# A change to a kernel

A Trainium2 kernel in raw Bass. Each change is traced through the code before it is run; then its result is given, and at the end why.

## The inputs

From the reference program:

~~~python
kernel_name = 'mk_adj_ffn_d1_adj_r2_904bc1'
~~~

The reference program's inputs, by name, type and shape:

~~~text
x: float32 [128, 128, 128]
adj: bool [128, 128, 128]
L0_gnn_W: float32 [128, 128]
L0_gnn_att_src: float32 [1, 4, 1, 32]
L0_gnn_att_dst: float32 [1, 4, 1, 32]
L0_ffn_ln1_w: float32 [128]
L0_ffn_ln2_w: float32 [128]
L0_ffn_wq: float32 [128, 128]
L0_ffn_wk: float32 [64, 128]
L0_ffn_wv: float32 [64, 128]
L0_ffn_wo: float32 [128, 128]
L0_ffn_router_w: float32 [8, 128]
L0_ffn_w1: float32 [8, 341, 128]
L0_ffn_w2: float32 [8, 128, 341]
L0_ffn_w3: float32 [8, 341, 128]
~~~

## The kernel

This version passes the check below. Parts that the changes do not touch are left out, as marked.

~~~python
from contextlib import ExitStack
import numpy as np
import concourse.bass as bass
from concourse import mybir
from concourse.alu_op_type import AluOpType as ALU
F32 = mybir.dt.float32
BF16 = mybir.dt.bfloat16
U8 = mybir.dt.uint8
U32 = mybir.dt.uint32
I32 = mybir.dt.int32
ACT = mybir.ActivationFunctionType
# ... lines 12 to 22 stand in the diff
NT = 2 * B + NE
TOK = B * L
# ... lines 25 to 27 left out
NW = NT // RING
NSMALL = 3 * NE + 1 + 2 * GB
# ... lines 30 to 49 stand in the diff
    small[:, 0:NE] = np.arange(NE)
    small[:, NE:2 * NE] = region
    small[:, 2 * NE] = p
    token = p[:, None] + np.arange(GB)[None] * L
    small[:, 3 * NE + 1:NSMALL] = np.tile(token - GB * L, (1, 2))
    small[:, NSMALL:NSMALL + GB * NE] = (token[:, :, None] + region).reshape(128, -1)
    small[:, NSMALL + GB * NE:] = np.tile(region - L, GB)
    e = np.arange(NE, dtype=np.float32)
    queue = np.zeros((128, 9 + NE * NE + NT16 * NE), np.float32)
# ... lines 59 to 68 stand in the diff
        def sb(name, shape, dt=F32):
            return ctx.enter_context(nc.sbuf_tensor(name, shape, dt))
        def sem(name):
            return ctx.enter_context(nc.semaphore(name))
        def two(name, shape, dt=F32):
            return [sb(f"{name}{i}", shape, dt) for i in range(2)]
# ... lines 75 to 78 left out
        ident = sb("ident", [128, 128])
        identb = sb("identb", [128, 128], BF16)
        tmp_f = sb("tmp_f", [128, 2, 128])
# ... lines 82 to 88 stand in the diff
        expno, region0, partno = small[:, 0:NE], small[:, NE:2 * NE], small[:, 2 * NE:2 * NE + 1]
        queue = sb("queue", [128, 9 + NE * NE + NT16 * NE])
        upto = queue[:, 9:9 + NE * NE].rearrange("p (a b) -> p a b", a=NE)
        tileno = queue[:, 9 + NE * NE:].rearrange("p (j e) -> p j e", e=NE)
        ln1c = sb("ln1c", [C, 1])
        ln2c = sb("ln2c", [C, 1])
        half = sb("half", [128, 2, GB])
        w_oc = sb("w_oc", [C, C])
# ... lines 97 to 104 stand in the diff
        w3_s = sb("w3_s", [C, NE, HID])
        w2_s = sb("w2_s", [128, NE, 3, C])
        xs = two("xs", [L, GB, C])
        adj8 = two("adj8", [L, GB, L], U8)
        mask = sb("mask", [L, GB, L], BF16)
# ... lines 110 to 131 stand in the diff
        fT, bs = sb("fT", [C, GB, L]), two("bs", [L, GB, C])
        lg, mx8, ix8 = sb("lg", [L, GB, NE]), sb("mx8", [L, GB, 8]), sb("ix8", [L, GB, 8], U32)
# ... lines 134 to 155 left out
        xT, sg, hu, hsT = two("xT", [C, 128]), two("sg", [128, HID]), two("hu", [128, HID]), two("hsT", [128, 3, 128])
        hg, ln2h = two("hg", [128, HID]), sb("ln2h", [C, 1])
        bank = [ctx.enter_context(nc.psum_tensor(f"bank{i}", [128, 512], F32)) for i in range(8)]
# ... lines 159 to 167 stand in the diff
        zs turn_dve turn_pool turn_pe turn_sp""".split()
        names += [f"{n}{r}" for n in ("xq",) for r in range(RING)]
# ... lines 170 to 178 stand in the diff
            def body(g, p, on):
                shifted = {"M": steps(g + 1, 1 - p), "B": steps(g - 1, 1 - p)}
                now = steps(g, p)
                for step in ORDER:
# ... lines 183 to 199 left out
            body(NG, 0, "ATE")
# ... lines 201 to 207 stand in the diff
        def nth_last(w, r):
# ... lines 209 to 212 left out
        def _(sp):
# ... lines 214 to 221 stand in the diff
            sp.dma_start(rout[:, 0:NE], router).then_inc(S["ld_c"], 16)
            for h in range(NH):
                sp.dma_start(att[h * HD:(h + 1) * HD, h:h + 1], att_src[h]).then_inc(S["ld_c"], 16)
                sp.dma_start(att[h * HD:(h + 1) * HD, NH + h:NH + h + 1], att_dst[h]).then_inc(S["ld_c"], 16)
            assert len(loads) + 1 + 2 * NH == NCONST
            def steps(g, p):
# ... lines 228 to 234 stand in the diff
                    if isinstance(n, int) and n == 1:
                        sp.dma_start(w1_s[:], w1).then_inc(S["ld_w"], 16)
                        sp.dma_start(w3_s[:], w3).then_inc(S["ld_w"], 16)
                        for c, (o, m) in enumerate(HC):
                            sp.dma_start(w2_s[0:m, :, c, :], w2[:, o:o + m, :].rearrange("e p c -> p e c")).then_inc(S["ld_w"], 16)
# ... lines 240 to 243 left out
                def load_tile(r):
# ... lines 245 to 256 left out
                    if is_last(w):
                        n = nth_last(w, r)
                        row = sp.value_load(rowi[0:1, n:n + 1], min_val=0, max_val=(NE * REGION - 1) * L)
                        src = routed[bass.ds(row, L), :]
                    else:
                        tile = sp.value_load(tri[p][0:1, r:r + 1], min_val=0, max_val=NE * REGION - 1)
                        src = by_tile[bass.ds(tile, 1)].rearrange("a p c -> p (a c)")
# ... lines 264 to 266 left out
                return {"nx": nx, "f": f, "l": load_tile}
            phase1(sp, steps)
            sp.wait_ge(S["bst0"], 16 * (NG // 2))
            sp.wait_ge(S["bst1"], 16 * (NG // 2))
            sp.wait_ge(S["zs"], 16 * NT)
        @block.gpsimd
        def _(pool):
# ... lines 274 to 288 stand in the diff
                    n, q = g + 1, 1 - p
                    pool.wait_ge(S[f"al{q}"], (n - q) * 8 + 16)
                    if late(n, 1):
                        pool.wait_ge(S["P_ps"], 4 * n)
                    pool.sem_inc(S["turn_pool"], 1)
                    pool.tensor_scalar(mask[:], adj8[q][:], BIG, -BIG, ALU.mult, ALU.add).then_inc(S["mask"], 1)
# ... lines 295 to 297 left out
                    pool.tensor_tensor(rstd[:], ve_g[:], half[:, 0, :], ALU.pow).then_inc(S["rstd"], 1)
                def na():
# ... lines 300 to 302 left out
                    pool.tensor_tensor(rr[:], va[:], half[:], ALU.pow).then_inc(S["norm_a"], 1)
                def ms_():
# ... lines 305 to 308 left out
                    pool.tensor_tensor(r3[:], ve_t[:], half[:, 0, :], ALU.pow).then_inc(S["r3"], 1)
                    if late(t, 2):
# ... lines 311 to 322 stand in the diff
                        pool.wait_ge(S["fx1"], t + 1)
                        pool.sem_inc(S["turn_pool"], 1)
                    pool.indirect_dma_start(routed, bass.IndirectOffsetOnAxis(slot[p][:, i:i + 1], 0),
                                            fx[i // GB][p][:, i % GB, :], None).then_inc(S[f"sc{p}"], 16)
# ... lines 327 to 332 left out
                def scatter(r):
# ... lines 334 to 342 left out
                    if late(k, 1):
# ... lines 344 to 360 stand in the diff
                        act.wait_ge(S["P_ps"], 4 * g)
                    act.activation(xnT[:].rearrange("c b l -> c (b l)"), g2[:], ACT.Copy).then_inc(S["xnT"], 1)
# ... lines 363 to 369 stand in the diff
                    if late(g, 1):
# ... lines 371 to 392 stand in the diff
                        act.wait_ge(S["ve_t"], t)
                        act.wait_ge(S["sq"], t)
                    for j in range(GB):
                        last = act.activation(sq[:, j, :], x2[:, j, :], ACT.Square, accum_out=ms[:, j:j + 1])
                    last.then_inc(S["sq"], 1)
                def f_():
# ... lines 399 to 404 left out
                    for j in range(GB):
                        last = act.activation(fx[1][p][:, j, 0:C], x2[:, j, :], ACT.Copy, scale=r3[:, j:j + 1])
                    last.then_inc(S["fx1"], 1)
                def lg_():
                    act.wait_ge(S["route"], ROUTE * t + 10)
                    act.activation(e8[:], d8[:], ACT.Exp).then_inc(S["e8"], 1)
                def exp1(j):
# ... lines 412 to 426 stand in the diff
                    if late(g, 1) or j >= 2:
                        act.wait_ge(S["pv1"], 4 * g + j - 1)
                    act.activation(pT1[j % 2][:].rearrange("c b l -> c (b l)"), g2[:], ACT.Copy).then_inc(S["pT1"], 1)
                def out2(j):
                    act.wait_ge(S["pT2_ps"], 4 * a + j + 1)
# ... lines 432 to 437 stand in the diff
                        act.activation(w1_s[:], w1_s[:], ACT.Copy, scale=ln2c[:]).then_inc(S["wscale"], 1)
                        act.activation(w3_s[:], w3_s[:], ACT.Copy, scale=ln2h[:]).then_inc(S["wscale"], 1)
                k8 = (g - 4) * RING
                def gate(r):
# ... lines 442 to 444 left out
                    act.activation(sg[r % 2][:], h1_p[:, 0:HID], ACT.Tanh, scale=0.5).then_inc(S["sg"], 1)
                def out_h(r):
                    act.wait_ge(S["htr"], k8 + r + 1)
                    if late(k8, 1) or r >= 2:
# ... lines 449 to 457 stand in the diff
        def _(dve):
            dve.wait_ge(S["ld_c"], 16 * NCONST)
# ... lines 460 to 466 left out
            dve.tensor_scalar(ln2h[:], ln2c[:], 0.5, None, ALU.mult)
            dve.memset(dend[:], 0.0)
# ... lines 469 to 481 stand in the diff
                def link(ins, last=True):
                    n_route[0] += 1
                    ins.then_inc(S["route"], 1)
                    if last:
                        dve.wait_ge(S["route"], ROUTE * t + n_route[0])
                def nx():
# ... lines 488 to 494 left out
                    for j in range(GB):
                        dve.wait_ge(S["st_g"], 4 * n + j + 1)
                        dve.sem_inc(S["turn_dve"], 1)
                        dve.bn_aggr(mv_g[:, j, :], st_g[:, j, :]).then_inc(S["mv_g"], 1)
# ... lines 499 to 505 stand in the diff
                    for j in range(GB):
                        dve.bn_stats(st_a[:, j, :], x1[pa][:, j, :]).then_inc(S["st_a"], 1)
                    for j in range(GB):
                        dve.wait_ge(S["st_a"], 4 * a + j + 1)
# ... lines 510 to 514 left out
                    dve.tensor_scalar(va[:, 1, :], v, 1.0 + EPS_RMS, EPS_RMS * EPS_LN, ALU.mult, ALU.add).then_inc(S["va"], 1)
                def xn_():
# ... lines 517 to 522 left out
                def hN_():
# ... lines 524 to 533 left out
                def wo_():
# ... lines 535 to 540 left out
                def ms_():
# ... lines 542 to 545 left out
                def f_():
                    dve.wait_ge(S["r3"], t + 1)
                    if late(t, 2):
                        dve.wait_ge(S[f"sc{p}"], 64 * (t - p))
# ... lines 550 to 588 stand in the diff
                        dve.wait_ge(S["e1"], 4 * g + j - 1)
                    u = ub[j % 2]
                    dve.scalar_tensor_tensor(out=u[:].rearrange("p h l -> p (h l)"), in0=tb[:].rearrange("p h l -> p (h l)"), scalar=0.2,
                                             in1=tb[:].rearrange("p h l -> p (h l)"), op0=ALU.mult, op1=ALU.max).then_inc(S["u"], 1)
# ... lines 593 to 595 left out
                    dve.tensor_reduce(nm1[:, j, :], u[:], AX.X, ALU.max, negate=True).then_inc(S["m1"], 1)
                def max2(j):
                    dve.wait_ge(S["s_ps"], 4 * a + j + 1)
                    if late(a, 1) and j == 0:
# ... lines 600 to 619 stand in the diff
                    dve.sem_inc(S["turn_dve"], 1)
                    for j in range(GB):
                        link(dve.max(mx8[:, j, :], lg[:, j, :]), j == GB - 1)
# ... lines 623 to 645 left out
                def route2():
# ... lines 647 to 688 left out
                def tab():
# ... lines 690 to 715 left out
                def out_x(r):
# ... lines 717 to 720 left out
                def gate(r):
# ... lines 722 to 726 left out
                def gated(r):
# ... lines 728 to 732 left out
                def weigh(r):
# ... lines 734 to 736 left out
                    if is_last(g - 4):
                        n = nth_last(g - 4, r)
# ... lines 739 to 753 stand in the diff
                return last
# ... lines 755 to 768 stand in the diff
                    if late(a, 1):
                        pe.wait_ge(S["y"], 4 * a)
                    flip(a1, hN).then_inc(S["hT_ps"], 1)
                def wo_():
                    pe.wait_ge(S["yT"], t + 1)
                    for j in range(GB):
                        last = pe.matmul(t2[:, j * C:(j + 1) * C], yT[:, j, :], wo_s[:], start=True, stop=True)
                    last.then_inc(S["wo_ps"], 1)
                def h_():
# ... lines 778 to 780 left out
                    w = NH * (HD + 1)
                    for j in range(GB):
# ... lines 783 to 806 stand in the diff
                        pe.wait_ge(S["hE"], 2 * g + 1)
                    else:
                        pe.wait_ge(S["t"], 4 * g + j)
                    ps = g0
                    pe.matmul(ps[:].rearrange("p (h l) -> p h l", h=NH), identb[:],
                              mask[:, j, :].unsqueeze(1).broadcast_to([L, NH, L]), start=True, stop=False)
                    for h in range(NH):
                        last = pe.matmul(ps[:, h * L:(h + 1) * L], wd[:, h, :], xnT[:, j, :], start=False, stop=h == NH - 1)
                    last.then_inc(S["P_ps"], 1)
                def score2(j):
                    if j == 0:
# ... lines 818 to 824 stand in the diff
                              causal[:].unsqueeze(1).broadcast_to([L, NH, L]), start=True, stop=False)
                    pe.matmul(a0[:], qT[:, j, :], kbd[:, j].rearrange("c h l -> c (h l)"), start=False, stop=True).then_inc(S["s_ps"], 1)
# ... lines 827 to 833 stand in the diff
                def probs2(j):
# ... lines 835 to 854 stand in the diff
                    flip(t2, fx[0][p]).then_inc(S["fT_ps"], 1)
                def lg_():
                    pe.wait_ge(S["fT"], t + 1)
                    for j in range(GB):
                        last = pe.matmul(t2[:, j * 128:(j + 1) * 128], fT[:, j, :], rout[:], start=True, stop=True)
                    last.then_inc(S["lg_ps"], 1)
                def rank():
                    pe.wait_ge(S["route"], ROUTE * t + 13)
                    for j in range(GB + 1):
                        o = t2[:, j * NE:(j + 1) * NE]
                        if j < GB:
                            last = pe.matmul(o, before[:], ohb[:, j, :], start=True, stop=j == 0)
                        for i in range(j):
                            last = pe.matmul(o, onesb[:], ohb[:, i, :], start=j == GB and i == 0, stop=i == j - 1)
# ... lines 869 to 895 left out
                def turn_h(r):
# ... lines 897 to 899 left out
                    for c, (o, n) in enumerate(HC):
                        last = pe.transpose(hs_p[0:n, c * 128:(c + 1) * 128], hu[r % 2][:, o:o + n], ident[:])
                    last.then_inc(S["htr"], 1)
                def down(r):
                    e = expert(r)
                    pe.wait_ge(S["hsT"], k8 + r + 1)
                    for c, (o, n) in enumerate(HC):
# ... lines 907 to 913 stand in the diff
def kernel(**inputs):
    import concourse.bacc as bacc
# ... lines 916 to 933 stand in the diff
    }
    arrays = {"in_" + k: np.ascontiguousarray(v) for k, v in arrays.items()}
    nc = bacc.Bacc("TRN2", target_bir_lowering=False, num_devices=1)
    args = [nc.dram_tensor(k, v.shape, mybir.dt.from_np(v.dtype), kind="ExternalInput").ap() for k, v in arrays.items()]
# ... lines 938 to 941 left out
~~~

## The check

Each version is built for the chip and then run in the instruction-level simulator with its race detector on. The run must end, and the outputs must be finite and agree with the reference within bounds. A version can fail by a data race, a semaphore race, a deadlock, NaN or inf, wrong values, a read of memory that it has not written, or a refusal by the build. The simulator fills memory that was never written with NaN and refuses most reads of bytes that still belong to an earlier tile.

## Change 1, to the kernel above

~~~diff
--- before.py
+++ after.py
@@ -12,11 +12,13 @@
 AX = mybir.AxisListType
 B, L, C = 128, 128, 128
 NH, HD = 4, 32
+NKV = NH // 2
+QK = (NH + NKV) * HD
+QKV = QK + NKV * HD
 NE, HID = 8, 341
 GB = 4
 NG = B // GB
-GW, HW = HD + 2, HD + 1
-SKEW = HD - 1
+GW = HD + 1
 HC = [(0, 128), (128, 128), (256, HID - 256)]
 ROW = C + 2
 REGION = B + 1
@@ -30,20 +32,19 @@
 SKIP = float(2 ** 20)
 EPS_LN, EPS_RMS, EPS_TOP = 1e-5, 1e-6, 1e-9
 ROUTE = 28
-ORDER = """T.yT G.xn A.hN E.l.0 E.l.1 E.x.0 G.h E.u.0 E.g.0 E.l.2 G.p1.0 E.t.0 E.x.1 A.q E.u.1 T.wo E.g.1 G.p1.1 E.x.2 T.ms E.s.0 A.kr E.d.0 A.k E.u.2 G.o1.0
-E.t.1 A.v E.s.1 T.f E.s.2 A.kk E.l.3 E.g.2 E.d.1 T.sc.0 G.p1.2 G.v1.0 E.x.3 A.s2.0 E.t.2 T.lg G.o1.1 E.u.3 T.sc.1 A.o2.0 E.d.2 G.v1.1 A.s2.1 E.x.4
-E.g.3 T.sc.2 A.v2.0 T.rank E.l.4 T.sc.3 G.o1.2 E.u.4 E.t.3 A.s2.2 E.s.3 A.o2.1 E.x.5 E.g.4 E.d.3 E.l.5 E.l.6 N.nx E.u.5 T.sc.4 E.t.4 G.p1.3 E.x.6
-A.s2.3 A.v2.1 G.v1.2 E.g.5 E.d.4 T.sc.5 E.u.6 E.s.4 E.t.5 T.sc.6 A.o2.2 T.tab E.d.5 E.g.6 E.x.7 G.o1.3 A.v2.2 G.v1.3 E.t.6 E.u.7 E.g.7 T.sc.7 E.d.6
-M.na E.s.5 A.o2.3 E.t.7 A.v2.3 E.d.7 E.s.6 E.l.7 E.s.7""".split()
+ORDER = """T.yT G.xn A.hN E.l.0 E.l.1 E.x.0 G.h E.u.0 E.g.0 E.l.2 G.p1.0 E.t.0 E.x.1 A.q E.u.1 T.wo E.g.1 G.p1.1 E.x.2 T.ms E.s.0 E.d.0 A.v A.k E.u.2 G.o1.0
+E.t.1 E.s.1 T.f E.s.2 A.kk E.l.3 E.g.2 E.d.1 T.sc.0 G.p1.2 G.v1.0 E.x.3 A.s2.0 E.t.2 T.lg G.o1.1 E.u.3 T.sc.1 A.o2.0 E.d.2 G.v1.1 A.s2.1 E.x.4 E.g.3
+T.sc.2 A.v2.0 T.rank E.l.4 T.sc.3 G.o1.2 E.u.4 E.t.3 A.s2.2 E.s.3 A.o2.1 E.x.5 E.g.4 E.d.3 E.l.5 E.l.6 N.nx E.u.5 T.sc.4 E.t.4 G.p1.3 E.x.6 A.s2.3
+A.v2.1 G.v1.2 E.g.5 E.d.4 T.sc.5 E.u.6 E.s.4 E.t.5 T.sc.6 A.o2.2 T.tab E.d.5 E.g.6 E.x.7 G.o1.3 A.v2.2 G.v1.3 G.ot E.t.6 E.u.7 E.g.7 T.sc.7 E.d.6 M.na
+E.s.5 A.o2.3 E.t.7 A.v2.3 A.rb E.d.7 E.s.6 E.l.7 E.s.7""".split()
 def tables():
     inv = (1.0 / 10000.0 ** (np.arange(0, HD, 2, dtype=np.float32) / HD)).astype(np.float32)
     fr = np.outer(np.arange(L, dtype=np.float32), inv)
     emb = np.concatenate([fr, fr], -1)
-    cos, sin = np.cos(emb).T.astype(np.float32), np.sin(emb).T.astype(np.float32)
-    sin = np.concatenate([-sin[:HD // 2], sin[HD // 2:]])
-    cos, sin = np.tile(cos, (NH, 1)), np.tile(sin, (NH, 1))
+    cos, sin = np.cos(emb).astype(np.float32), np.sin(emb).astype(np.float32)
+    sin = np.concatenate([-sin[:, :HD // 2], sin[:, HD // 2:]], 1)
     scale = np.float32(1.0) / np.sqrt(np.float32(HD))
-    rope = np.stack([cos * scale, sin * scale, cos, sin], 1).astype(np.float32)
+    rope = np.stack([np.concatenate([v * scale] * NH + [v] * NKV, 1) for v in (cos, sin)], 1).astype(np.float32)
     p = np.arange(128, dtype=np.float32)
     small = np.zeros((128, NSMALL + 2 * GB * NE), np.float32)
     region = np.arange(NE) * REGION * L + L
@@ -59,10 +60,10 @@
     queue[:, 0:9] = np.arange(9) * REGION + 1
     queue[:, 9:9 + NE * NE] = (e[None] <= e[:, None]).reshape(-1)
     queue[:, 9 + NE * NE:] = np.repeat(np.arange(NT16), NE)
-    return {"rope": rope.reshape(128, 4 * L), "queue": queue, "ident": np.eye(128, dtype=np.float32),
+    return {"rope": rope.reshape(128, 2 * QK), "queue": queue, "ident": np.eye(128, dtype=np.float32),
             "causal": np.where(np.tril(np.ones((L, L), bool)), 0.0, -BIG).astype(np.float32),
             "before": (p[:, None] < p[None]).astype(np.float32), "small": small}
-def gnn_moe_block(nc, x, adj, W, WT, att_src, att_dst, ln1, ln2, wq, wqr, wk, wkr, wv, wo, router,
+def gnn_moe_block(nc, x, adj, W, WT, att_src, att_dst, ln1, ln2, wqkv, wo, router,
                   w1, w3, w2, rope_h, ident_h, causal_h, before_h, small_h, queue_h, out):
     ctx = ExitStack()
     with ctx:
@@ -82,7 +83,7 @@
         causal = sb("causal", [128, 128], BF16)
         before = sb("before", [128, 128], BF16)
         onesb = sb("onesb", [128, 128], BF16)
-        rope = sb("rope", [128, 4, L])
+        rope = sb("rope", [128, 2, QK])
         small = sb("small", [128, NSMALL + 2 * GB * NE])
         tok_reg = small[:, NSMALL:NSMALL + GB * NE].rearrange("p (b e) -> p b e", e=NE)
         fore = small[:, NSMALL + GB * NE:].rearrange("p (b e) -> p b e", e=NE)
@@ -97,8 +98,7 @@
         att = sb("att", [C, 2 * NH])
         wh = sb("wh", [C, NH, HD + 1])
         wd = sb("wd", [C, NH, L])
-        projw = sb("projw", [C, 4, C])
-        wv_s = sb("wv_s", [C, C])
+        projw = sb("projw", [C, QKV])
         wo_s = sb("wo_s", [C, C])
         rout = sb("rout", [C, 128])
         w1_s = sb("w1_s", [C, NE, HID])
@@ -110,22 +110,24 @@
         st_g, mv_g = sb("st_g", [L, GB, 6]), sb("mv_g", [L, GB, 2])
         ve_g, rstd = sb("ve_g", [L, GB]), sb("rstd", [L, GB])
         xn, xnT = sb("xn", [L, GB, C]), sb("xnT", [C, GB, L])
-        hE = sb("hE", [L, GB, NH * GW + 1])
+        hE = sb("hE", [L, GB, NH, GW])
         tb, ub = sb("tb", [L, NH, L]), two("ub", [L, NH, L])
         nm1 = sb("nm1", [L, GB, NH])
         p1, pT1 = two("p1", [L, NH, L]), two("pT1", [L, NH, L])
-        ri1, og = sb("ri1", [L, GB, NH]), sb("og", [L, GB, C])
+        sum1, ri1 = sb("sum1", [L, GB, NH]), sb("ri1", [L, GB, NH])
+        ogT, og = sb("ogT", [C, GB, L]), sb("og", [L, GB, C])
         x1 = two("x1", [L, GB, C])
         st_a, mv_a = sb("st_a", [L, GB, 6]), sb("mv_a", [L, GB, 2])
         va, rr = sb("va", [L, 2, GB]), sb("rr", [L, 2, GB])
         z, hN, hT = two("z", [L, GB, C]), sb("hN", [L, GB, C]), sb("hT", [C, GB, L])
-        qa, qb, qT = sb("qa", [C, GB, L]), sb("qb", [C, GB, L]), sb("qT", [C, GB, L])
-        ka, kb, kk = sb("ka", [C, GB, L]), sb("kb", [C, GB, L]), sb("kk", [C, GB, L])
+        qc, qs, qk = sb("qc", [L, GB, QK]), sb("qs", [L, GB, QK]), sb("qk", [L, GB, QK])
+        qT = sb("qT", [C, GB, L])
         kbd = sb("kbd", [C, GB, NH, L])
-        vE = sb("vE", [L, GB, NH * HW + 2])
+        vE = sb("vE", [L, GB, NKV * HD])
         nm2 = sb("nm2", [L, GB, NH])
         p2, pT2 = two("p2", [L, NH, L]), two("pT2", [L, NH, L])
-        ri2, y = sb("ri2", [L, GB, NH]), two("y", [L, GB, C])
+        sum2, ri2 = sb("sum2", [L, GB, NH]), sb("ri2_", [L, GB, NH])
+        riE, yU = two("riE", [L, GB, C]), two("yU", [C, GB, L])
         yT, x2, sq = sb("yT", [C, GB, L]), sb("x2", [L, GB, C]), sb("sq", [L, GB, C])
         ms, ve_t, r3 = sb("ms", [L, GB]), sb("ve_t", [L, GB]), sb("r3", [L, GB])
         fx = [two(f"fx{k}", [L, GB, ROW]) for k in range(2)]
@@ -159,9 +161,10 @@
         g0, g2, a0, a1, t2, m0, m1, m2 = bank
         gp = [g0, g2]
         x_p, h1_p, h3_p, hs_p, y_p = m0, m0, m1, m2, m2
+        by_two = [ps[:].rearrange("p (b n) -> p b n", b=2) for ps in (a0, a1)]
         names = """ld_c ld_w prep0 prep prep_ps half_ ready wscale xl0 xl1 al0 al1
-        mask st_g mv_g ve_g rstd xn xnT_ps xnT hp_ps hE P_ps t u m1 e1 pT1_ps pT1 pv1 ri1 og x1
-        st_a mv_a va norm_a z hN hT_ps hT proj qa qb qT ka kb kk kd kp vE s_ps m2 e2
+        mask st_g mv_g ve_g rstd xn xnT_ps xnT hp_ps hE P_ps t u m1 e1 pT1_ps pT1 pv1 ogT og_ps ri1 riE og x1
+        st_a mv_a va norm_a z hN hT_ps hT proj qc qs qk qT_ps kT_ps qT kd kp vE s_ps m2 e2
         pT2_ps pT2 pv2 ri2 y yT_ps yT wo_ps x2 sq ve_t r3 fx fx1 fT_ps fT lg_ps route e8 onehot
         rank_ps base bst0 bst1 sc0 sc1 pad padsc tabw table
         last xtr xT h1 h3 htr sg hg hu hsT yp ys
@@ -170,9 +173,6 @@
         TABLE = 14
         S = {n: sem("s_" + n) for n in names}
         block = ctx.enter_context(nc.Block())
-        def heads(ps, at, n):
-            a = ps[:, 0:1]
-            return bass.AP(a.tensor, a.offset + at, [a.ap[0], [128 + SKEW, NH], [1, n]])
         def late(v, k):
             return not isinstance(v, int) or v >= k
         def phase1(eng, steps):
@@ -201,7 +201,7 @@
             body(NG + 1, 1, "TE")
             for w in range(NW - 3, NW):
                 body(w + 4, w % 2, "E")
-        NCONST = 17 + 2 * NH
+        NCONST = 13 + 2 * NH
         by_tile = routed.rearrange("(n p) c -> n p c", p=L)
         def is_last(w):
             return isinstance(w, int) and w >= NW - 2
@@ -214,8 +214,7 @@
             loads = [(ident[:], ident_h), (tmp_f[:, 0, :], causal_h), (tmp_f[:, 1, :], before_h),
                      (small[:], small_h), (queue[:], queue_h), (rope[:].rearrange("p a b -> p (a b)"), rope_h),
                      (ln1c[:], ln1.rearrange("(c a) -> c a", a=1)), (ln2c[:], ln2.rearrange("(c a) -> c a", a=1)),
-                     (w_oc[:], W), (wv_s[:], wv), (wo_s[:], wo), (wh[:, :, 0:HD], WT.rearrange("c (h d) -> c h d", h=NH))]
-            loads += [(projw[:, i, :], s) for i, s in enumerate((wq, wqr, wk, wkr))]
+                     (w_oc[:], W), (projw[:], wqkv), (wo_s[:], wo), (wh[:, :, 0:HD], WT.rearrange("c (h d) -> c h d", h=NH))]
             for d, s in loads:
                 sp.dma_start(d, s).then_inc(S["ld_c"], 16)
             sp.wait_ge(S["prep0"], 2)
@@ -228,7 +227,7 @@
                 def nx():
                     n, q = g + 1, 1 - p
                     if late(n, 2):
-                        sp.wait_ge(S["x1"], 4 * (n - 1))
+                        sp.wait_ge(S["x1"], n - 1)
                         sp.wait_ge(S["mask"], n - 1)
                     sp.dma_start(xs[q][:], x[bass.ds(n * GB, GB)].rearrange("b l c -> l b c")).then_inc(S[f"xl{q}"], 16)
                     sp.dma_start(adj8[q][:], adj[bass.ds(n * GB, GB)].rearrange("b l c -> l b c")).then_inc(S[f"al{q}"], 16)
@@ -274,15 +273,13 @@
             pool.memset(att[:], 0.0).then_inc(S["prep0"], 1)
             pool.memset(rout[:], 0.0).then_inc(S["prep0"], 1)
             pool.memset(half[:], -0.5).then_inc(S["half_"], 1)
-            pool.memset(hE[:], 1.0).then_inc(S["ready"], 0 + 1)
             pool.memset(padx[:], 0.0).then_inc(S["prep0"], 1)
             pool.wait_ge(S["prep0"], 3)
             pool.iota(padx[:, :, C].bitcast(I32), pattern=[[L, GB]], base=0,
                       channel_multiplier=1).then_inc(S["ready"], 1)
-            pool.memset(vE[:], 1.0).then_inc(S["ready"], 1)
             pool.memset(kbd[:], 0.0).then_inc(S["ready"], 1)
             pool.wait_ge(S["half_"], 1)
-            pool.wait_ge(S["ready"], 4)
+            pool.wait_ge(S["ready"], 2)
             def steps(g, p):
                 a, t = g - 1, g - 2
                 def nx():
@@ -311,12 +308,12 @@
                         pool.wait_ge(S[f"bst{p}"], 8 * (t - p))
                     pool.wait_ge(S["x2"], t + 1)
                     pool.tensor_tensor(bs[p][:], x1[p][:], x2[:], ALU.add).then_inc(S["base"], 1)
-                def v1(j):
-                    pool.wait_ge(S["og"], 4 * g + j + 1)
-                    if j == 0 and late(g, 2):
+                def ot():
+                    pool.wait_ge(S["og"], g + 1)
+                    if late(g, 2):
                         pool.wait_ge(S["hN"], 4 * (g - 1))
                         pool.wait_ge(S["base"], g - 1)
-                    pool.tensor_tensor(x1[p][:, j, :], xs[p][:, j, :], og[:, j, :], ALU.add).then_inc(S["x1"], 1)
+                    pool.tensor_tensor(x1[p][:], xs[p][:], og[:], ALU.add).then_inc(S["x1"], 1)
                 def sc(i):
                     if i == 0:
                         pool.wait_ge(S["route"], ROUTE * t + ROUTE)
@@ -344,17 +341,12 @@
                         pool.wait_ge(S["zs"], 16 * k)
                     pool.indirect_dma_start(out_rows, bass.IndirectOffsetOnAxis(xt[r][:, C:C + 1].bitcast(I32), 0),
                                             ys[r][:], None, compute_op=ALU.add).then_inc(S["zs"], 16)
-                return {"nx": nx, "na": na, "ms": ms_, "v1": v1, "sc": sc, "s": scatter}
+                return {"nx": nx, "na": na, "ms": ms_, "ot": ot, "sc": sc, "s": scatter}
             phase1(pool, steps)
         @block.scalar
         def _(act):
             def steps(g, p):
-                a, t = g - 1, g - 2
-                def yT_():
-                    act.wait_ge(S["yT_ps"], t + 1)
-                    if late(t, 1):
-                        act.wait_ge(S["wo_ps"], t)
-                    act.activation(yT[:].rearrange("c b l -> c (b l)"), t2[:], ACT.Copy).then_inc(S["yT"], 1)
+                a, t, pa = g - 1, g - 2, 1 - p
                 def xn_():
                     act.wait_ge(S["xnT_ps"], g + 1)
                     if late(g, 1):
@@ -363,7 +355,7 @@
                 def hN_():
                     act.wait_ge(S["hT_ps"], a + 1)
                     if late(a, 1):
-                        act.wait_ge(S["proj"], 5 * a)
+                        act.wait_ge(S["proj"], 2 * a)
                     act.activation(hT[:].rearrange("c b l -> c (b l)"), a1[:], ACT.Copy).then_inc(S["hT"], 1)
                 def h():
                     act.wait_ge(S["hp_ps"], g + 1)
@@ -371,22 +363,24 @@
                         act.wait_ge(S["pv1"], 4 * g)
                         act.wait_ge(S["t"], 4 * g)
                     for i in range(2):
-                        act.activation(hE[:, 2 * i:2 * i + 2, 0:NH * GW].rearrange("p b (h w) -> p b h w", w=GW)[:, :, :, 0:HD + 1],
-                                       gp[i][:, 0:2 * NH * (HD + 1)].rearrange("p (b h w) -> p b h w", b=2, h=NH),
-                                       ACT.Copy).then_inc(S["hE"], 1)
+                        act.activation(hE[:, 2 * i:2 * i + 2].rearrange("p b h w -> p (b h w)"),
+                                       gp[i][:, 0:2 * NH * GW], ACT.Copy).then_inc(S["hE"], 1)
                 def v():
-                    act.wait_ge(S["proj"], 5 * a + 5)
+                    act.wait_ge(S["proj"], 2 * a + 2)
                     if late(a, 1):
                         act.wait_ge(S["pv2"], 4 * a)
-                    act.activation(vE[:, :, 0:NH * HW].rearrange("p b (h w) -> p b h w", w=HW)[:, :, :, 0:HD],
-                                   a0[:].rearrange("p (b h w) -> p b h w", b=GB, h=NH), ACT.Copy).then_inc(S["vE"], 1)
+                    for i in range(2):
+                        last = act.activation(vE[:, 2 * i:2 * i + 2, :], by_two[i][:, :, QK:QKV], ACT.Copy)
+                    last.then_inc(S["vE"], 1)
                 def kk_():
-                    act.wait_ge(S["kk"], a + 1)
+                    act.wait_ge(S["qT_ps"], a + 1)
                     if late(a, 1):
                         act.wait_ge(S["s_ps"], 4 * a)
+                    act.activation(qT[:].rearrange("c b l -> c (b l)"), a0[:], ACT.Copy).then_inc(S["qT"], 1)
+                    act.wait_ge(S["kT_ps"], a + 1)
                     for h in (2, 3):
-                        o = slice(h * HD, (h + 1) * HD)
-                        act.activation(kbd[o, :, h, :], kk[o, :, :], ACT.Copy).then_inc(S["kp"], 1)
+                        o, kv = slice(h * HD, (h + 1) * HD), slice(h % NKV * HD, (h % NKV + 1) * HD)
+                        act.activation(kbd[o, :, h, :], a1[kv, :].rearrange("c (b l) -> c b l", b=GB), ACT.Copy).then_inc(S["kp"], 1)
                 def wo_():
                     act.wait_ge(S["x2"], t + 1)
                     if late(t, 1):
@@ -412,15 +406,21 @@
                     act.wait_ge(S["m1"], 4 * g + j + 1)
                     if late(g, 1) or j >= 2:
                         act.wait_ge(S["pT1_ps"], 4 * g + j - 1)
+                    if late(g, 1) and j == 0:
+                        act.wait_ge(S["ri1"], g)
                     for h in range(NH):
-                        last = act.activation(p1[j % 2][:, h, :], ub[j % 2][:, h, :], ACT.Exp, bias=nm1[:, j, h:h + 1])
+                        last = act.activation(p1[j % 2][:, h, :], ub[j % 2][:, h, :], ACT.Exp, bias=nm1[:, j, h:h + 1],
+                                              accum_out=sum1[:, j, h:h + 1])
                     last.then_inc(S["e1"], 1)
                 def exp2(j):
                     act.wait_ge(S["m2"], 4 * a + j + 1)
                     if late(a, 1) or j >= 2:
                         act.wait_ge(S["pT2_ps"], 4 * a + j - 1)
+                    if late(a, 1) and j == 0:
+                        act.wait_ge(S["ri2"], a)
                     for h in range(NH):
-                        last = act.activation(p2[j % 2][:, h, :], a0[:, h * L:(h + 1) * L], ACT.Exp, bias=nm2[:, j, h:h + 1])
+                        last = act.activation(p2[j % 2][:, h, :], a0[:, h * L:(h + 1) * L], ACT.Exp, bias=nm2[:, j, h:h + 1],
+                                              accum_out=sum2[:, j, h:h + 1])
                     last.then_inc(S["e2"], 1)
                 def out1(j):
                     act.wait_ge(S["pT1_ps"], 4 * g + j + 1)
@@ -432,6 +432,16 @@
                     if late(a, 1) or j >= 2:
                         act.wait_ge(S["pv2"], 4 * a + j - 1)
                     act.activation(pT2[j % 2][:].rearrange("c b l -> c (b l)"), a1[:], ACT.Copy).then_inc(S["pT2"], 1)
+                def values1(j):
+                    act.wait_ge(S["pv1"], 4 * g + j + 1)
+                    if late(g, 1):
+                        act.wait_ge(S["og_ps"], g)
+                    act.activation(ogT[:, j, :], g2[:, 0:L], ACT.Copy).then_inc(S["ogT"], 1)
+                def values2(j):
+                    act.wait_ge(S["pv2"], 4 * a + j + 1)
+                    if late(a, 2):
+                        act.wait_ge(S["yT"], a - 1)
+                    act.activation(yU[pa][:, j, :], a1[:, 0:L], ACT.Copy).then_inc(S["y"], 1)
                 def rank():
                     if isinstance(g, int) and g == 2:
                         act.wait_ge(S["ld_w"], 16 * 5)
@@ -449,9 +459,9 @@
                         act.wait_ge(S["yp"], k8 + r - 1)
                     act.activation(hsT[r % 2][:, 0:2, :].rearrange("p a b -> p (a b)"), hs_p[:, 0:256], ACT.Copy)
                     act.activation(hsT[r % 2][0:HC[2][1], 2, :], hs_p[0:HC[2][1], 256:384], ACT.Copy).then_inc(S["hsT"], 1)
-                return {"yT": yT_, "xn": xn_, "hN": hN_, "h": h, "v": v, "kk": kk_, "wo": wo_, "f": f_, "lg": lg_, "rank": rank,
+                return {"xn": xn_, "hN": hN_, "h": h, "v": v, "kk": kk_, "wo": wo_, "f": f_, "lg": lg_, "rank": rank, "v1": values1, "v2": values2,
                         "p1": exp1, "s2": exp2, "o1": out1, "o2": out2, "u": gate, "t": out_h}
-            act.wait_ge(S["ready"], 4)
+            act.wait_ge(S["ready"], 2)
             act.wait_ge(S["prep"], 1)
             phase1(act, steps)
         @block.vector
@@ -469,13 +479,12 @@
             dve.tensor_copy(taken[0][:], queue[:, 0:NE + 1])
             dve.tensor_copy(taken[1][:], queue[:, 0:NE + 1])
             dve.tensor_scalar(projw[:], projw[:], ln1c[:], None, ALU.mult)
-            dve.tensor_scalar(wv_s[:], wv_s[:], ln1c[:], None, ALU.mult)
             dve.tensor_scalar(rout[:], rout[:], ln2c[:], None, ALU.mult)
             dve.wait_ge(S["prep_ps"], 1)
             dve.tensor_copy(wh[:, :, HD], a0[:, 0:NH])
             dve.tensor_copy(wd[:], a0[:, NH:2 * NH].unsqueeze(2).broadcast_to([C, NH, L])).then_inc(S["prep"], 1)
             dve.wait_ge(S["prep"], 1)
-            dve.wait_ge(S["ready"], 4)
+            dve.wait_ge(S["ready"], 2)
             def steps(g, p):
                 a, t, pa = g - 1, g - 2, 1 - p
                 n_route = [0]
@@ -499,7 +508,7 @@
                     dve.wait_ge(S["mv_g"], 4 * n + 4)
                     dve.tensor_scalar(ve_g[:], mv_g[:, :, 1], EPS_LN, None, ALU.add).then_inc(S["ve_g"], 1)
                 def na():
-                    dve.wait_ge(S["x1"], 4 * a + 4)
+                    dve.wait_ge(S["x1"], a + 1)
                     if late(a, 1):
                         dve.wait_ge(S["norm_a"], a)
                         dve.wait_ge(S["hN"], 4 * a)
@@ -550,39 +559,37 @@
                     for j in range(GB):
                         dve.tensor_scalar(fx[0][p][:, j, 0:C], x2[:, j, :], r3[:, j:j + 1], None,
                                           ALU.mult).then_inc(S["fx"], 1)
-                def turn(dst, src, i, n):
-                    dve.wait_ge(S["proj"], 5 * a + n)
-                    return dve.tensor_tensor(dst[:], src[:].rearrange("c (b l) -> c b l", b=GB),
-                                             rope[:, i, :].unsqueeze(1).broadcast_to([C, GB, L]), ALU.mult)
+                def parted(v, half):
+                    return v.rearrange("p b (h a i) -> p b h a i", a=2, i=HD // 2)[:, :, :, half, :]
                 def q_():
                     if late(a, 1):
+                        dve.wait_ge(S["qk"], a)
+                        dve.wait_ge(S["kT_ps"], a)
+                    for i in range(2):
+                        two_b, src = slice(2 * i, 2 * i + 2), by_two[i][:, :, 0:QK]
+                        dve.wait_ge(S["proj"], 2 * a + i + 1)
+                        dve.tensor_tensor(qc[:, two_b, :], src, rope[:, 0:1, :].broadcast_to([L, 2, QK]), ALU.mult).then_inc(S["qc"], 1)
+                        for half_ in range(2):
+                            dve.tensor_tensor(parted(qs[:, two_b, :], half_), parted(src, 1 - half_),
+                                              parted(rope[:, 1:2, :], half_).broadcast_to([L, 2, NH + NKV, HD // 2]),
+                                              ALU.mult).then_inc(S["qs"], 1)
+                    dve.wait_ge(S["qc"], 2 * a + 2)
+                    dve.wait_ge(S["qs"], 4 * a + 4)
+                    dve.tensor_tensor(qk[:], qc[:], qs[:], ALU.add).then_inc(S["qk"], 1)
+                def kk_():
+                    dve.wait_ge(S["kT_ps"], a + 1)
+                    if late(a, 1):
                         dve.wait_ge(S["s_ps"], 4 * a)
-                        dve.wait_ge(S["kp"], 2 * a)
-                        dve.wait_ge(S["kd"], 2 * a)
-                    turn(qa, a0, 0, 1).then_inc(S["qa"], 1)
-                    turn(qb, a1, 1, 2).then_inc(S["qb"], 1)
-                    dve.wait_ge(S["qa"], a + 1)
-                    dve.wait_ge(S["qb"], a + 1)
-                    dve.tensor_tensor(qT[:], qa[:], qb[:], ALU.add).then_inc(S["qT"], 1)
-                def k_():
-                    turn(ka, a0, 2, 3).then_inc(S["ka"], 1)
-                def kr_():
-                    turn(kb, a1, 3, 4).then_inc(S["kb"], 1)
-                def kk_():
-                    dve.wait_ge(S["ka"], a + 1)
-                    dve.wait_ge(S["kb"], a + 1)
-                    dve.tensor_tensor(kk[:], ka[:], kb[:], ALU.add).then_inc(S["kk"], 1)
-                    dve.wait_ge(S["kk"], a + 1)
                     for h in (0, 1):
                         o = slice(h * HD, (h + 1) * HD)
-                        dve.tensor_copy(kbd[o, :, h, :], kk[o, :, :]).then_inc(S["kd"], 1)
+                        dve.tensor_copy(kbd[o, :, h, :], a1[o, :].rearrange("c (b l) -> c b l", b=GB)).then_inc(S["kd"], 1)
                 def scores1(j):
                     dve.wait_ge(S["P_ps"], 4 * g + j + 1)
                     dve.wait_ge(S["hE"], 2 * g + 2)
                     if late(g, 1) or j:
                         dve.wait_ge(S["u"], 4 * g + j)
                     dve.tensor_tensor(tb[:], g0[:].rearrange("p (h l) -> p h l", h=NH),
-                                      hE[:, j, 0:NH * GW].rearrange("p (h w) -> p h w", w=GW)[:, :, HD:HD + 1].broadcast_to([L, NH, L]),
+                                      hE[:, j, :, HD:HD + 1].broadcast_to([L, NH, L]),
                                       ALU.add).then_inc(S["t"], 1)
                     dve.wait_ge(S["t"], 4 * g + j + 1)
                     if late(g, 1) or j >= 2:
@@ -600,20 +607,32 @@
                         dve.wait_ge(S["e2"], 4 * a)
                     dve.tensor_reduce(nm2[:, j, :], a0[:].rearrange("p (h l) -> p h l", h=NH), AX.X, ALU.max,
                                       negate=True).then_inc(S["m2"], 1)
-                def mix(j, ps, pv, ri, s_ri, dst, s_dst, one, n):
-                    dve.wait_ge(S[pv], 4 * n + j + 1)
-                    dve.reciprocal(ri[:, j, :], heads(ps, one, 1).rearrange("p h a -> p (h a)")).then_inc(S[s_ri], 1)
-                    dve.wait_ge(S[s_ri], 4 * n + j + 1)
-                    dve.tensor_tensor(dst[:, j, :].rearrange("p (h d) -> p h d", h=NH), heads(ps, 0, HD),
-                                      ri[:, j, :].unsqueeze(2).broadcast_to([L, NH, HD]), ALU.mult).then_inc(S[s_dst], 1)
-                def mix1(j):
-                    if late(g, 1) and j == 0:
-                        dve.wait_ge(S["x1"], 4 * g)
-                    mix(j, g2, "pv1", ri1, "ri1", og, "og", GW - 1, g)
-                def mix2(j):
-                    if late(a, 2) and j == 0:
+                def ot():
+                    dve.wait_ge(S["e1"], 4 * g + 4)
+                    if late(g, 1):
+                        dve.wait_ge(S["x1"], g)
+                    dve.reciprocal(ri1[:], sum1[:]).then_inc(S["ri1"], 1)
+                    dve.wait_ge(S["ri1"], g + 1)
+                    dve.wait_ge(S["og_ps"], g + 1)
+                    dve.tensor_tensor(og[:].rearrange("p b (h d) -> p (b h) d", h=NH),
+                                      g2[:].rearrange("p (n d) -> p n d", d=HD),
+                                      ri1[:].rearrange("p b h -> p (b h)").unsqueeze(2).broadcast_to([L, GB * NH, HD]),
+                                      ALU.mult).then_inc(S["og"], 1)
+                def rb():
+                    dve.wait_ge(S["e2"], 4 * a + 4)
+                    if late(a, 2):
                         dve.wait_ge(S["yT_ps"], a - 1)
-                    mix(j, a1, "pv2", ri2, "ri2", y[pa], "y", HD, a)
+                    dve.reciprocal(ri2[:], sum2[:]).then_inc(S["ri2"], 1)
+                    dve.wait_ge(S["ri2"], a + 1)
+                    dve.tensor_copy(riE[pa][:].rearrange("p b (h d) -> p (b h) d", h=NH),
+                                    ri2[:].rearrange("p b h -> p (b h)").unsqueeze(2).broadcast_to([L, GB * NH, HD])).then_inc(S["riE"], 1)
+                def yT_():
+                    dve.wait_ge(S["yT_ps"], t + 1)
+                    dve.wait_ge(S["y"], 4 * t + 4)
+                    if late(t, 1):
+                        dve.wait_ge(S["wo_ps"], t)
+                    dve.tensor_tensor(yT[:].rearrange("c b l -> c (b l)"), t2[:], yU[p][:].rearrange("c b l -> c (b l)"),
+                                      ALU.mult).then_inc(S["yT"], 1)
                 def route1():
                     dve.wait_ge(S["lg_ps"], t + 1)
                     link(dve.tensor_copy(lg[:], t2[:].rearrange("p (b n) -> p b n", b=GB)[:, :, 0:NE]))
@@ -739,15 +758,15 @@
                         dve.tensor_scalar(ys[r][:], y_p[:, 0:C], xt[r][:, C + 1:C + 2], fresh[:, n:n + 1], ALU.mult, ALU.mult).then_inc(S["ys"], 1)
                     else:
                         dve.tensor_scalar(ys[r][:], y_p[:, 0:C], xt[r][:, C + 1:C + 2], None, ALU.mult).then_inc(S["ys"], 1)
-                return {"nx": nx, "na": na, "xn": xn_, "hN": hN_, "wo": wo_, "ms": ms_, "f": f_, "q": q_, "k": k_, "kr": kr_, "kk": kk_, "lg": route1,
-                        "rank": route2, "tab": tab, "p1": scores1, "s2": max2, "v1": mix1, "v2": mix2, "x": out_x, "u": gate, "g": gated, "d": weigh}
+                return {"nx": nx, "na": na, "xn": xn_, "hN": hN_, "wo": wo_, "ms": ms_, "f": f_, "q": q_, "kk": kk_, "lg": route1,
+                        "rank": route2, "tab": tab, "p1": scores1, "s2": max2, "ot": ot, "rb": rb, "yT": yT_, "x": out_x, "u": gate, "g": gated, "d": weigh}
             phase1(dve, steps)
         @block.tensor
         def _(pe):
             pe.wait_ge(S["ld_c"], 16 * NCONST)
             pe.matmul(a0[:, 0:2 * NH], w_oc[:], att[:], start=True, stop=True).then_inc(S["prep_ps"], 1)
             pe.wait_ge(S["prep"], 1)
-            pe.wait_ge(S["ready"], 4)
+            pe.wait_ge(S["ready"], 2)
             def flip(ps, src, n=GB):
                 for j in range(n):
                     last = pe.transpose(ps[:, j * 128:(j + 1) * 128], src[:, j, 0:128], ident[:])
@@ -755,14 +774,17 @@
             def steps(g, p):
                 a, t, pa = g - 1, g - 2, 1 - p
                 def yT_():
-                    pe.wait_ge(S["y"], 4 * t + 4)
+                    pe.wait_ge(S["riE"], t + 1)
                     if late(t, 1):
                         pe.wait_ge(S["route"], ROUTE * t)
-                    flip(t2, y[p]).then_inc(S["yT_ps"], 1)
+                    flip(t2, riE[p]).then_inc(S["yT_ps"], 1)
+                def ot():
+                    pe.wait_ge(S["ogT"], 4 * g + 4)
+                    flip(g2, ogT).then_inc(S["og_ps"], 1)
                 def xn_():
                     pe.wait_ge(S["xn"], 4 * g + 4)
                     if late(g, 1):
-                        pe.wait_ge(S["og"], 4 * g)
+                        pe.wait_ge(S["og"], g)
                     flip(g2, xn).then_inc(S["xnT_ps"], 1)
                 def hN_():
                     pe.wait_ge(S["hN"], 4 * a + 4)
@@ -783,24 +805,21 @@
                         last = pe.matmul(gp[j // 2][:, (j % 2) * w:(j % 2 + 1) * w], xnT[:, j, :],
                                          wh[:].rearrange("c h w -> c (h w)"), start=True, stop=True)
                     last.then_inc(S["hp_ps"], 1)
-                hTf = hT[:].rearrange("c b l -> c (b l)")
                 def q_():
                     pe.wait_ge(S["hT"], a + 1)
                     if late(a, 1):
                         pe.wait_ge(S["e2"], 4 * a)
-                    pe.matmul(a0[:], projw[:, 0, :], hTf, start=True, stop=True).then_inc(S["proj"], 1)
-                    pe.matmul(a1[:], projw[:, 1, :], hTf, start=True, stop=True).then_inc(S["proj"], 1)
+                    for j in range(GB):
+                        last = pe.matmul(by_two[j // 2][:, j % 2, :], hT[:, j, :], projw[:], start=True, stop=True)
+                        if j % 2:
+                            last.then_inc(S["proj"], 1)
                 def k_():
-                    pe.wait_ge(S["qa"], a + 1)
-                    pe.matmul(a0[:], projw[:, 2, :], hTf, start=True, stop=True).then_inc(S["proj"], 1)
-                def kr_():
-                    pe.wait_ge(S["qb"], a + 1)
-                    pe.matmul(a1[:], projw[:, 3, :], hTf, start=True, stop=True).then_inc(S["proj"], 1)
-                def v_():
-                    pe.wait_ge(S["ka"], a + 1)
-                    for j in range(GB):
-                        last = pe.matmul(a0[:, j * C:(j + 1) * C], hT[:, j, :], wv_s[:], start=True, stop=True)
-                    last.then_inc(S["proj"], 1)
+                    pe.wait_ge(S["qk"], a + 1)
+                    pe.wait_ge(S["vE"], a + 1)
+                    flip(a0, qk).then_inc(S["qT_ps"], 1)
+                    for j in range(GB):
+                        last = pe.transpose(a1[0:NKV * HD, j * L:(j + 1) * L], qk[:, j, NH * HD:QK], ident[:])
+                    last.then_inc(S["kT_ps"], 1)
                 def term1(j):
                     pe.wait_ge(S["mask"], g + 1)
                     if j == 0:
@@ -818,7 +837,6 @@
                         pe.wait_ge(S["qT"], a + 1)
                         pe.wait_ge(S["kd"], 2 * a + 2)
                         pe.wait_ge(S["kp"], 2 * a + 2)
-                        pe.wait_ge(S["vE"], a + 1)
                     else:
                         pe.wait_ge(S["e2"], 4 * a + j)
                     pe.matmul(a0[:].rearrange("p (h l) -> p h l", h=NH), identb[:],
@@ -827,7 +845,7 @@
                 def probs1(j):
                     pe.wait_ge(S["e1"], 4 * g + j + 1)
                     if j:
-                        pe.wait_ge(S["og"], 4 * g + j)
+                        pe.wait_ge(S["ogT"], 4 * g + j)
                     else:
                         pe.wait_ge(S["hE"], 2 * g + 2)
                     flip(g2, p1[j % 2]).then_inc(S["pT1_ps"], 1)
@@ -835,20 +853,16 @@
                     pe.wait_ge(S["e2"], 4 * a + j + 1)
                     if j:
                         pe.wait_ge(S["y"], 4 * a + j)
-                    else:
-                        pe.wait_ge(S["kb"], a + 1)
                     flip(a1, p2[j % 2]).then_inc(S["pT2_ps"], 1)
                 def values1(j):
                     pe.wait_ge(S["pT1"], 4 * g + j + 1)
                     for h in range(NH):
-                        o = h * (GW - SKEW)
-                        last = pe.matmul(g2[:, h * 128:(h + 1) * 128], pT1[j % 2][:, h, :], hE[:, j, o:o + 128], start=True, stop=True)
+                        last = pe.matmul(g2[h * HD:(h + 1) * HD, 0:L], hE[:, j, h, 0:HD], pT1[j % 2][:, h, :], start=True, stop=True)
                     last.then_inc(S["pv1"], 1)
                 def values2(j):
                     pe.wait_ge(S["pT2"], 4 * a + j + 1)
                     for h in range(NH):
-                        o = h * (HW - SKEW)
-                        last = pe.matmul(a1[:, h * 128:(h + 1) * 128], pT2[j % 2][:, h, :], vE[:, j, o:o + 128], start=True, stop=True)
+                        last = pe.matmul(a1[h * HD:(h + 1) * HD, 0:L], vE[:, j, h % NKV * HD:(h % NKV + 1) * HD], pT2[j % 2][:, h, :], start=True, stop=True)
                     last.then_inc(S["pv2"], 1)
                 def f_():
                     pe.wait_ge(S["fx"], 4 * t + 4)
@@ -907,7 +921,7 @@
                         last = pe.matmul(y_p[:, 0:C], hsT[r % 2][0:n, c, :], w2_s[0:n, bass.ds(e, 1), c, :].rearrange("p a c -> p (a c)"),
                                          start=c == 0, stop=c == 2)
                     last.then_inc(S["yp"], 1)
-                return {"yT": yT_, "xn": xn_, "hN": hN_, "wo": wo_, "h": h_, "t": turn_h, "q": q_, "k": k_, "kr": kr_, "v": v_, "f": f_, "lg": lg_,
+                return {"yT": yT_, "ot": ot, "xn": xn_, "hN": hN_, "wo": wo_, "h": h_, "t": turn_h, "q": q_, "k": k_, "f": f_, "lg": lg_,
                         "rank": rank, "p1": term1, "s2": score2, "o1": probs1, "o2": probs2, "v1": values1, "v2": values2,
                         "x": turn_x, "u": up, "d": down}
             phase1(pe, steps)
@@ -916,18 +930,14 @@
     from concourse.bass_utils import run_bass_kernel_spmd
     a = {k.replace("L0_", ""): np.asarray(v) for k, v in inputs.items()}
     tb = tables()
-    wqh = a["ffn_wq"].reshape(NH, HD, C)
-    wkh = np.repeat(a["ffn_wk"].reshape(NH // 2, HD, C), 2, 0)
-    wvh = np.repeat(a["ffn_wv"].reshape(NH // 2, HD, C), 2, 0)
-    def turned(w):
-        return np.concatenate([w[:, HD // 2:], w[:, :HD // 2]], 1)
-    def cols(w):
-        return w.reshape(C, C).T
+    def grouped(w):
+        return w.reshape(NKV, 2, HD, C).swapaxes(0, 1).reshape(C, C)
+    wqkv = np.concatenate([grouped(a["ffn_wq"]), a["ffn_wk"], a["ffn_wv"]])
     arrays = {
         "x": a["x"], "adj": a["adj"], "W": a["gnn_W"], "WT": a["gnn_W"].T,
         "att_src": a["gnn_att_src"].reshape(NH, HD, 1), "att_dst": a["gnn_att_dst"].reshape(NH, HD, 1),
-        "ln1": a["ffn_ln1_w"], "ln2": a["ffn_ln2_w"], "wq": cols(wqh), "wqr": cols(turned(wqh)),
-        "wk": cols(wkh), "wkr": cols(turned(wkh)), "wv": cols(wvh), "wo": a["ffn_wo"].T, "router": a["ffn_router_w"].T,
+        "ln1": a["ffn_ln1_w"], "ln2": a["ffn_ln2_w"], "wqkv": wqkv.T,
+        "wo": grouped(a["ffn_wo"].T), "router": a["ffn_router_w"].T,
         "w1": a["ffn_w1"].transpose(2, 0, 1), "w3": a["ffn_w3"].transpose(2, 0, 1), "w2": a["ffn_w2"].transpose(0, 2, 1),
         "rope_h": tb["rope"], "ident_h": tb["ident"], "causal_h": tb["causal"], "before_h": tb["before"],
         "small_h": tb["small"], "queue_h": tb["queue"],
~~~

### Trace

**Step 1. Hunks in order.**
- Constants: `NKV=2`, `QK=192`, `QKV=256`, `GW=33`; `HW` and `SKEW` go.
- `ORDER`: loses `A.kr`; moves `A.v` before `A.k`; gains `G.ot` and `A.rb`.
- `tables`: rope becomes token-major, `[128, 2*192]`.
- Buffers: `rope`, `projw`, `hE`, `vE` reshaped; `sum1`, `sum2`, `ogT`, `qc`, `qs`, `qk`, `riE`, `yU` are new; `y`, `qa`, `qb`, `ka`, `kb`, `kk`, `wv_s` go.
- `by_two` views banks a0 and a1 as 2 x 256. Semaphore names change; `heads` goes; `NCONST=13+2*NH`.
- SP: loads, and the `x1` wait. Pool: two memsets go, `v1` becomes `ot`.
- ACT: `yT` leaves, `v1`/`v2` arrive, `kk` copies qT and kbd from PSUM, the exps gain `accum_out`.
- DVE: rope by token, `kk`, `ot`, `rb`, `yT`. PE: `q`, `k`, `ot`, transposed PV matmuls.
- Host: grouped heads, fused `wqkv`.

**Step 2. Start-up counts.** The list holds ident, two tmp_f, small, queue, rope, ln1c, ln2c, w_oc, projw, wo_s, wh: 12. Adding the router and 8 att loads gives 21 = 13+8. `ready` is now raised by iota and the kbd memset: 2, and the printed waits in Pool, ACT, DVE and PE ask for 2. Are the ones in hE and vE still needed? Denominators now come from `accum_out`, and ACT writes all of hE (2 x 264 values) and vE (2 x 2 x 64) before use.

**Step 3. Head permutation.** `grouped` reshapes to (kv, r, HD, C) and swaps, so new head h' = 2r+kv and its key head is h' % 2. `kbd` uses `h % NKV` and `values2` uses `vE[:, j, h % NKV * HD...]`: h'=3 takes kv 1, as needed. `wo` rows get the same order through `grouped(a["ffn_wo"].T)`. Concatenated rows 128+64+64 = 256, transposed `[128,256]`, match `projw`.

**Step 4. Rope.** Columns are 4 heads of scaled cos, then 2 unscaled, so q carries the scale. `parted(qs, 0)` takes src half 1 times sin half 0, which is negated; half 1 takes src half 0 times +sin. That is rotate-half. Each operand has three free dims (2, 6, 16), with one PSUM input and one SBUF input. The Trainium skill's PSUM page allows VectorE at most one tensor input from PSUM, so this is legal, as are `ot` (g2 x ri1) and `yT` (t2 x yU).

**Step 5. Banks a0 and a1 through group a.** PE `q` waits `hT >= a+1` (ACT has read a1) and `e2 >= 4a` (a0 free). j=0,1 fill a0, j=2,3 fill a1, with `proj` at 2a+1 and 2a+2. DVE `q` waits `proj 2a+i+1`; ACT `v` waits `2a+2`. PE `k` overwrites both banks: it waits `qk >= a+1`, which follows `qc 2a+2` and `qs 4a+4`, and `vE >= a+1`. Both readers are done. `score2(0)` overwrites a0 after `qT >= a+1`; `probs2(0)` overwrites a1 with no kb wait, but PE already waited `kd` and `kp` at 2a+2 in `score2(0)`, earlier in `ORDER`. Writes against reads are ordered.

**Step 6. Can ACT and DVE read one bank together?** After `proj 2a+2`, DVE reads columns 0:192 and ACT columns 192:256 of the same banks. After `kT_ps`, DVE copies `a1[0:32]`, `a1[32:64]` while ACT copies the same rows for h=2,3. No semaphore orders these read pairs. The PSUM page of the Trainium skill says two engines on one bank and quadrant collide on the chip, reads included. Every access here is a read, so no byte is contested by a write; whether the simulator's detector reports read pairs is not settled by the printed lines. This stays open as the main risk.

**Step 7. WAR on qc, qs, qk, kbd, qT.** DVE at a=1 waits `qk >= 1` and `kT_ps >= 1`; the kT transposes follow the qT ones on PE, so both are past. kbd and qT rewrites wait `s_ps >= 4a`, after all four scores. The k transpose reads `[128,64]` and writes `a1[0:64]`; only rows 0:64 are read.

**Step 8. G path, g2.** For j: PE transposes p1 into g2, ACT `o1` copies, PE `v1` writes four 32-row outputs at 0/32/64/96, ACT copies `g2[:, 0:L]` to ogT and raises `ogT`. For j > 0 `probs1(j)` waits `ogT >= 4g+j`; for j = 0 it waits `hE >= 2g+2`. The matmul is hE^T times pT1, so the output is head-dim by token. The four outputs land in distinct quadrants, each with `start=True`, and a first matmul clears only its own quadrants. `G.ot`: PE waits `ogT 4g+4` and flips into g2; DVE waits `og_ps`, writes og; the next `xn` waits `og >= g`. With g=1 and 31 the ogT reuse test is `og_ps >= g`; g=0 has none.

**Step 9. Sums.** ACT writes `sum1[:, j, h]`; DVE waits `e1 4g+4`, inverts and waits `ri1 g+1`. The next group's `exp1(0)` waits `ri1 >= g`. `sum2` does the same with `ri2 >= a`. Reuse of `ri1` and og waits `x1 >= g`. Is `ri2` rewritten while the earlier riE copy reads it? DVE `yT` in the same body waits `yT_ps >= t+1`, reached only after `riE`, so the copy is finished.

**Step 10. Deferred normalisation.** riE[pa] is rewritten after `yT_ps >= a-1`, so group a-2 has been flipped. yU[pa] is rewritten after `yT >= a-1`. DVE `yT` uses yU[p] with t=g-2, the same parity. The flip of riE gives rows h*32+d against token, matching yU. `wo_ps >= t` protects yT; `route >= ROUTE*t` protects t2. Next `hN` on a1 waits `y >= 4a`, now raised by ACT's read of a1.

**Step 11. x1 as one increment.** Pool `ot` raises it once; DVE `na` waits a+1, SP `nx` waits n-1 for reuse of group n-2. Both agree. Every printed user of the old factor 4 changed.

**Step 12. Cycles.** PE: q, p1.1, k, o1.0. ACT: v before o1.0, kk before s2.0 and v1.0. DVE: q long before kk. PE `k` needs vE (ACT, after q) and qk (DVE, after q). Pool `ot` sits before `T.sc.7` and `M.na`; its og depends on no later Pool step. PE `ot` follows v1.3. No cycle appears, drains "ATE" and "TE" included, where rb of group 31 runs in body NG before T.yT in NG+1.

**Step 13. Space.** Removed and added buffers net to about +2 KiB per partition; the total cannot be formed from what is printed.

**Step 14. Weighing.** Values, counts and write orders close. The riskiest new access is the shared reading of a0 and a1 by ACT and DVE; the overwrite after it is closed by `pe.wait_ge(S["vE"], a + 1)` beside the `qk` wait. A report of the read pair as a bank conflict would be the likeliest failure, and then B. The forecast is a pass.

Verdict before the run: it passes the check (chance of passing: 70 in 100).

### Result

The version failed with a data race.

~~~text
PsumBankConflict: PSUM bank conflict (core 0): Activation READ(bank3) and the earlier DVE READ(bank3) both use PSUM bank 3, partitions 0-31, and nothing orders them: the earlier instruction is DVE instruction #86 and engine Activation is only synchronized with DVE instructions through #85.
Prior Instruction I-13717 : DVE TensorCopy wait:S[s_kT_ps]>=1 out=[dt.float32@kbd_set:[[2048, 32], [512, 4], [1, 128]]] in=[dt.float32@bank3_set:[[512, 32], [1, 512]]]  update:S[s_kd]++1
Current Instruction I-7458 : ACT Activation wait:S[s_kT_ps]>=1 out=[dt.float32@kbd_set+131328:[[2048, 32], [512, 4], [1, 128]]] in=[dt.float32@bank3_set:[[512, 32], [1, 512]], 0, 1, 0] func=ActivationFunctionType.Copy  update:S[s_kp]++1
~~~

## Trying a fix

Step 6 found it. Bank 3 is a1: DVE `kk_` (I-13717) and Activation `kk_` (I-7458) read partitions 0-31 after `s_kT_ps`>=1, with nothing ordering Activation after DVE #86. Activation needs `kd`; its `v` needs `qk` for step 6's other pair.

~~~diff
--- before.py
+++ after.py
@@ -368,4 +368,5 @@
                 def v():
                     act.wait_ge(S["proj"], 2 * a + 2)
+                    act.wait_ge(S["qk"], a + 1)
                     if late(a, 1):
                         act.wait_ge(S["pv2"], 4 * a)
@@ -379,4 +380,5 @@
                     act.activation(qT[:].rearrange("c b l -> c (b l)"), a0[:], ACT.Copy).then_inc(S["qT"], 1)
                     act.wait_ge(S["kT_ps"], a + 1)
+                    act.wait_ge(S["kd"], 2 * a + 2)
                     for h in (2, 3):
                         o, kv = slice(h * HD, (h + 1) * HD), slice(h % NKV * HD, (h % NKV + 1) * HD)
~~~

DVE raises `kd` twice per group, so 2a+2 puts both its a1 reads before Activation's. `qk` at a+1 follows every DVE read of a0 and a1 in `q_`. DVE waits on nothing later from Activation in either step, and the next increments follow these waits through PE, so neither deadlock nor semaphore race should appear. No space is added. The remaining risk is a second fault in the large rewrite that this early stop hid. Chance of passing: 80 in 100.

The patched version passed the check.

The run confirms that no conflict remains in the simulator; the patched version was not run on a chip. The `kd` wait cures the fault and gives up the overlap of the two engines' `a1` copies. It orders a little more than the banks require: DVE's copy for h=1 reads partitions 32-63 and Activation's for h=2 reads partitions 0-31, so those two share no quadrant. "Its `v` needs `qk`" is too strong: with group G active, `exp1(1)` already orders that pair through `m1`. The `qk` wait also covers the sum in SBUF, more than the banks require, and no run tested it alone.

## Why change 1 failed

The deciding rule stands in the message and on the PSUM page of the Trainium skill: two engines may not use one bank and 32-partition quadrant unordered, reads included.

Before change 1 both engines copied from `kk` in SBUF, so these lines shared no PSUM bank.

A chip would suffer too if the reads overlap: the skill page measured ScalarE and VectorE reads raising `PSUM_COLLISION` and mostly returning wrong data.

The trace in hindsight. Step 6 found the pair and kept it open as the main risk, but leaned on this: "Every access here is a read, so no byte is contested by a write", leaving the detector "not settled by the printed lines". The absence of a write settles nothing: the skill page cited in that step counts reads. Step 14 then forecast a pass over a pair that no wait orders.

Step 6 also went too far on its first pair. With group G active, `A.v` follows `G.p1.1` on ACT; `exp1(1)` waits for `m1`, which DVE raises after `q`, and `q` itself waits for its `qs` and `qc`. Those reads are ordered there. In the last "ATE" body the order would rest on `x2`, whose raiser is left out; the patched version orders them there by `qk`.

To carry over. When a change makes different engines access PSUM, list the bank and 32-partition quadrants of each access, and require an order, by a direct wait or through other waits, between any two accesses by different engines that share a bank and quadrant, even if both only read.
